# A change to a kernel

A Trainium2 kernel in raw Bass. Each change is traced through the code before it is run; then its result is given, and at the end why.

## The inputs

From the reference program:

~~~python
kernel_name = 'mk_gnn_resnorm_d2_gnn_r64_2f5480'
~~~

The reference program's inputs, by name, type and shape:

~~~text
x: float32 [50000, 128]
src: int32 [12500]
dst: int32 [12500]
edge_attr_128: float32 [12500, 128]
edge_type_8: int32 [12500]
L0_gnn_W_node: float32 [128, 128]
L0_gnn_b_node: float32 [128]
L0_gnn_W_edge: float32 [128, 128]
L0_gnn_b_edge: float32 [128]
L0_gnn_W_msg: float32 [128, 128]
L0_gnn_b_msg: float32 [128]
L1_gnn_W: float32 [2, 8, 128, 128]
L1_gnn_att_q: float32 [2, 128, 1]
L1_gnn_att_k: float32 [2, 128, 1]
L1_gnn_bias: float32 [2, 128]
~~~

## The kernel

This version passes the check below. Parts that the changes do not touch are left out, as marked.

~~~python
from contextlib import ExitStack
import concourse.bass as bass
from concourse import mybir
ALU = mybir.AluOpType
ACT = mybir.ActivationFunctionType
AX = mybir.AxisListType
F32 = mybir.dt.float32
BF16 = mybir.dt.bfloat16
I32 = mybir.dt.int32
U8 = mybir.dt.uint8
P = 128
EPS = 1e-5
SLOPE = 0.2
BIG = 1.0e30
SKIP = 1.0e6
G = 7
class Tally:
    def __init__(self, eng, sem):
        self.eng, self.sem, self.n = eng, sem, 0
    def of(self, ins):
        ins.then_inc(self.sem, 1)
        self.n += 1
        return ins
    def wait(self, n=None):
        self.eng.wait_ge(self.sem, self.n if n is None else n)
    def step(self, ins):
        self.of(ins)
        self.wait()
def graph_layers(nc, x, src, dst, ea, typ, w_node, b_node, w_edge, b_edge, w_msg, b_msg, w_rel, att_q,
                 att_k, bias, out):
    N, D = x.shape
    E = src.shape[0]
    R = w_rel.shape[1]
    TL = -(-E // P)
    NG = TL // G
    EP = P * TL
    QF, LAST = E // P, E % P
    GD = G * D
    HALVES = ((0, 512), (512, GD))
    SL = TL
    SC = SL // 2
    assert SL == 2 * SC
    FULL, REST = E // SL, E % SL
    assert D == P and TL % G == 0 and NG % 2 == 0 and QF == TL - 1 and 0 < LAST < P
    assert FULL == P - 1 and 0 < REST < SL
    BR = 10
    BC = N // P // BR
    BREM = N - BC * BR * P
    assert BREM <= P and (N // P) % BR == 0
    SLOTS = 3
    SQ = 4
    K_A = 3
    LT = NG - 1
    K_H = [K_A + LT, K_A + LT + 1 + 13]
    K_M = [K_H[0] + 1, K_H[1] + 3]
    K_E = [K_H[1], BC + 1]
    END = NG * (R - 1)
    TURN = [0] + [5 * g - 1 - max(0, g - NG + 3) for g in range(1, NG)]
    HA = 8
    N0 = (TURN[HA - 1] + 4, TURN[NG - 1] + 4)
    PIECES = 8
    STORE = [n + PIECES - 1 for n in N0]
    SUMS = [STORE[0] + o for o in (5, 8, 12, 16, 20, 23, 27, 30)]
    assert len(SUMS) == HA
    for g in range(HA, NG):
        SUMS.append(max(SUMS[-1] + 4, STORE[1] + 5, (g + 1) * (R - 1) + (4 if g < NG - 1 else 2)))
    SPARE = HA - 1
    SPREAD = [max(STORE[g >= HA], (g + 1) * (R - 1)) for g in range(NG - 1)]
    SPREAD.append(max(STORE[1], SUMS[SPARE]) + 1)
    REFILLS = [g for g in range(NG) if g != SPARE] + [SPARE]
    SLOTS_ALL = SUMS[-1] + 10
    assert STORE[1] < END
    CARRIES = ("keys", "turn", "turn", "max", None, "sum", "whole", None)
    GS = G + G % 2
    W = 2 * BR + 2 * GS
    XD, XS = 2 * BR, 2 * BR + GS
    assert BR % 2 == 0 and SQ % 2 == 0
    assert 0 < K_E[1] - K_M[1] < NG and SUMS[HA] > STORE[1] + 2
    x1_table = nc.dram_tensor("x1_table", (EP, D), F32).ap()
    h1_table = nc.dram_tensor("h1_table", (EP, D), F32).ap()
    typ_rows = nc.dram_tensor("typ_rows", (TL, P), U8).ap()
    same_rows = nc.dram_tensor("same_rows", (TL, P), U8).ap()
    alpha_rows = nc.dram_tensor("alpha_rows", (TL, P), F32).ap()
    with ExitStack() as ctx:
        def sb(name, shape, dt=F32):
            return ctx.enter_context(nc.sbuf_tensor(name, shape, dt))
        def sem(name):
            return ctx.enter_context(nc.semaphore(name))
        xs = sb("xs", [P, TL, D])
        ys = sb("ys", [P, TL, D])
        xd = sb("xd", [P, TL, D])
        work = sb("work", [P, 2, GD])
        stage = sb("stage", [P, SLOTS * BR * D])
        opT = sb("opT", [P, 2, GD])
        typB = sb("typB", [P, 2, GD], U8)
        sameB = sb("sameB", [P, 2, GD], U8)
        wr = sb("wr", [P, R, D])
        q8c = sb("q8c", [P, TL, R])
        q8r = sb("q8r", [TL, R, P])
        mixed = sb("mixed", [P, 2, P])
        identS = sb("identS", [P, P + 1 + R])
        carryF = sb("carryF", [TL, TL])
        carryB = sb("carryB", [TL, TL])
        relu_row = sb("relu_row", [P, 2, P])
        turn = sb("turn", [P, P + 1])
        far = sb("far", [1, TL])
        hotE = sb("hot_edges", [P, TL, R], U8)
        wqk = sb("wqk", [P, 2, 2 * R])
        qk = sb("qk", [P, 2, 2])
        bcol = sb("bcol", [P, 8])
        first = sb("first", [P, 2])
        tail = sb("tail", [P, 1])
        skip = sb("skip", [P, 1])
        keep = sb("keep", [TL, 2])
        epsc = sb("epsc", [P, 1])
        srcI = sb("srcI", [P, TL], I32)
        dstG = sb("dstG", [P, TL], I32)
        outI = sb("outI", [P, TL], I32)
        posI = sb("posI", [P, TL], I32)
        src1 = sb("src1", [P, TL])
        rcpC = sb("rcpC", [P, TL])
        same, nxt, pre, suf, gate, rcp, qR, t0, keyed = (sb("r_" + n, [TL, P]) for n in
                                                          ("same", "next", "pre", "suf", "gate", "rcp", "q", "t0", "keyed"))
        lg_a, fm_a, mx_a = (sb("r_" + n, [P, P]) for n in ("lg", "fm", "m"))
        colbf = sb("colbf", [P, 2, 2, SC + 1], BF16)
        st = sb("st", [P, 2, W, 3])
        sd = sb("sd", [P, 2, W])
        rs = sb("rs", [P, 2, W])
        nm = sb("nm", [P, 2, W])
        b_mean = sb("b_mean", [P, 1])
        junk = sb("junk", [P, SQ, D], U8)
        ps_y = ctx.enter_context(nc.psum_tensor("ps_y", [P, 2, 1024], F32))
        ps_t = ctx.enter_context(nc.psum_tensor("ps_t", [P, 1024], F32))
        ps_k = ctx.enter_context(nc.psum_tensor("ps_k", [P, 512], F32))
        ps_s = ctx.enter_context(nc.psum_tensor("ps_s", [P, 512], F32))
        ident = identS[:, 1:P + 1]
        identW = identS[:, 1:P + 1 + R]
        QW = P + R
        m_node, m_edge = mixed[:, 0, :], mixed[:, 1, :]
        hot = mixed[0:TL].rearrange("p a b -> p (a b)").bitcast(U8).rearrange("p (r e) -> p r e", e=P)
        lg, fm, mx = (a[0:TL, :] for a in (lg_a, fm_a, mx_a))
        lgC, fmC, mxC = (a[:, 0:TL] for a in (lg_a, fm_a, mx_a))
        k8c = opT[:, 1, 0:TL * R].rearrange("p (t r) -> p t r", r=R)
        kcol = opT[:, 1, TL * R:TL * R + TL]
        S0 = 6 * G
        def scr(n, width=1):
            return xd[:, S0 + n:S0 + n + width, :].rearrange("p a b -> p (a b)")
        srcR, typR, dstR, prevR, nextR = (scr(n)[0:TL, :].bitcast(I32) for n in range(5))
        dstS, aboveS, diffS, lowS = (scr(5 + n)[:, 0:SL].bitcast(I32) for n in range(4))
        srcF, dstF, outF = (scr(9 + n)[0:TL, :] for n in range(3))
        w_sm = scr(12, 3).rearrange("p (a b) -> p a b", a=3)
        w_mT = scr(15)
        diags = scr(16, 2)[0:TL, 0:2 * TL]
        spread = scr(18, 2)[0:TL, :]
        typ8, same8 = (scr(21 + n)[0:TL, 0:P // 4].bitcast(U8) for n in range(2))
        ones = scr(55)
        wT = xd[:, S0 + 23:S0 + 23 + 2 * R, :]
        w_all = xd[:, S0 + 23 + 2 * R:S0 + 23 + 4 * R, :]
        srcB = work[:, 0, :].bitcast(I32)
        stepT = work[:, 1, :].bitcast(BF16).rearrange("p (u e) -> p u e", u=2)
        hits = wr[:, 0:4, :].rearrange("p a b -> p (a b)").bitcast(BF16)[:, 0:G * SC].rearrange("p (t c) -> p t c", c=SC)
        def slot(c):
            b = c % SLOTS
            return stage[:, b * BR * D:(b + 1) * BR * D].rearrange("p (r d) -> p r d", d=D)
        def rows_of(c):
            return 1 if c == BC else BR
        def squared(k):
            return SQ if K_H[0] < k <= BC else 0
        def grp(t, g):
            return t[:, g * G:g * G + G, :]
        def cols_of(t, g):
            return grp(t, g).rearrange("p a b -> p (a b)")
        def grpc(t, g):
            return t[:, g * G:g * G + G]
        def masked(n):
            return work[:, n % 3, :] if n % 3 < 2 else opT[:, 0, :]
        def alpha_home(g):
            return cols_of(xs, SPARE if g == NG - 1 else g)
        def scored(t):
            o = t // 3 * 512 + t % 3 * QW
            return ps_t[:, o:o + QW]
        def scored_last(b):
            o = b * 512 + 3 * QW
            return ps_t[:, o:o + (P // 2, P // 2 + R)[b]]
        def back(t):
            return ps_s[:, t * P:(t + 1) * P] if t < 4 else ps_k[:, (t - 4) * P:(t - 3) * P]
        def wide(ap, n):
            return ap.unsqueeze(2).to_broadcast([ap.shape[0], ap.shape[1], n])
        def mid(ap, n):
            return ap.unsqueeze(1).to_broadcast([ap.shape[0], n, ap.shape[1]])
        src_in = sem("src_in"); idx_in = sem("idx_in"); par_in = sem("par_in"); w0_in = sem("w0_in"); w1_in = sem("w1_in")
        ea_in = [sem(f"ea_in{c}") for c in range(NG // 2)]
        flags_out = sem("flags_out"); srcB_in = sem("srcB_in")
        typB_in = [sem(f"typB_in{u}") for u in range(2)]
        sameB_in = [sem(f"sameB_in{u}") for u in range(2)]
        bulk_in = [sem(f"bulk_in{b}") for b in range(SLOTS)]
        bulk_out = [sem(f"bulk_out{b}") for b in range(SLOTS)]
        xs_in = [[sem(f"xs_in{j}{u}") for u in range(2)] for j in range(3)]
        xd_in = [sem(f"xd_in{u}") for u in range(2)]
        tab_out = [[sem(f"tab_out{j}{u}") for u in range(2)] for j in range(2)]
        rows_out = sem("rows_out")
        skips = sem("skips"); consts = sem("consts"); fills = sem("fills")
        src_f = sem("src_f"); src_T = sem("src_T"); src_r = sem("src_r"); flags_f = sem("flags_f")
        dst_f = sem("dst_f"); dst_T = sem("dst_T"); dst_r = sem("dst_r")
        diag_r = sem("diag_r"); diag_p = sem("diag_p"); deg_r = sem("deg_r"); deg_T = sem("deg_T")
        wmT_p = sem("wmT_p"); wmT_s = sem("wmT_s"); wrT_p = sem("wrT_p"); wrT_s = sem("wrT_s")
        bsum_r = sem("bsum_r"); mix_p = sem("mix_p"); mix_s = sem("mix_s"); c_r = sem("c_r")
        wqk_p = sem("wqk_p"); wqk_s = sem("wqk_s"); prol_d = sem("prol_d")
        pro = sem("dve_steps")
        b_sum = sem("b_sum"); b_sd = sem("b_sd"); b_rs = sem("b_rs"); b_norm1 = sem("b_norm1"); b_norm2 = sem("b_norm2")
        b_shift = sem("b_shift"); b_sq = sem("b_sq")
        p_step = sem("p_step"); p_row = sem("p_row"); p_ready = sem("p_ready")
        a_T = sem("a_T"); a_Ts = sem("a_Ts"); a_msg = sem("a_msg"); a_ys = sem("a_ys"); a_scan = sem("a_scan")
        a_norm = sem("a_norm")
        x_sum = sem("x_sum"); x_sd = sem("x_sd"); x_rs = sem("x_rs")
        x_T = sem("x_T"); x_used = sem("x_used")
        f_sum = sem("f_sum"); f_sd = sem("f_sd"); f_rs = sem("f_rs")
        f_rows = [sem(f"f_rows{j}") for j in range(3)]
        f_q = [sem(f"f_q{j}") for j in range(2)]; f_qs = [sem(f"f_qs{j}") for j in range(2)]
        q_T = sem("q_T"); q_used = sem("q_used")
        cy_in = sem("cy_in"); cy_ps = sem("cy_ps")
        w_diff = sem("w_diff")
        m_T = [sem(f"m_T{j}") for j in range(2)]; m_Ts = [sem(f"m_Ts{j}") for j in range(2)]
        m_mask = [sem(f"m_mask{j}") for j in range(2)]; m_used = [sem(f"m_used{j}") for j in range(2)]
        m_ys = [sem(f"m_ys{j}") for j in range(2)]
        k_s = [sem(f"k_s{j}") for j in range(2)]; k_c = [sem(f"k_c{j}") for j in range(2)]
        s_arg = [sem(f"s_arg{j}") for j in range(2)]; s_exp = [sem(f"s_exp{j}") for j in range(2)]
        s_alpha = [sem(f"s_alpha{j}") for j in range(2)]
        al_out = sem("al_out"); al_in = [sem(f"al_in{g}") for g in range(NG)]
        g_mul = [sem(f"g_mul{j}") for j in range(2)]
        g_scan = [sem(f"g_scan{j}") for j in range(2)]; g_act = [sem(f"g_act{j}") for j in range(2)]
        g_T = [sem(f"g_T{j}") for j in range(2)]; last_used = sem("last_used")
        refill = sem("refill")
        x_bulk = x[0:BC * BR * P].rearrange("(p r) d -> p r d", p=P)
        o_bulk = out[0:BC * BR * P].rearrange("(p r) d -> p r d", p=P)
        x1_rows = x1_table.rearrange("(t p) d -> p t d", p=P)
        h1_rows = h1_table.rearrange("(t p) d -> p t d", p=P)
        src_pad = src.unsqueeze(0)
        typ_flat = typ_rows.rearrange("t p -> (t p)").unsqueeze(0)
        same_flat = same_rows.rearrange("t p -> (t p)").unsqueeze(0)
        alpha_flat = alpha_rows.rearrange("t p -> (t p)").unsqueeze(0)
        Q16 = QF // 16 * 16
        BLOCKS = ((0, Q16), (Q16, QF))
        WHOLE = ((0, 112), (112, FULL))
        N_IDX = 4 + 3 + 3 + 3 + 3 + 2
        N_PAR = 15
        block = ctx.enter_context(nc.Block())
        @block.sync
        def _(sp):
            def load_rows(dest, v, s):
                for lo, hi in BLOCKS:
                    sp.dma_start(dest[lo:hi, :], v[lo * P:hi * P].rearrange("(t p) -> t p", p=P)).then_inc(s, 16)
                sp.dma_start(dest[QF:TL, 0:LAST], v[QF * P:E].unsqueeze(0)).then_inc(s, 16)
            def src_spread(g):
                if (g + 1) * GD <= E:
                    sp.dma_start(srcB, src_pad[:, g * GD:(g + 1) * GD].to_broadcast([P, GD])).then_inc(srcB_in, 16)
                    return
                real = E - g * GD
                sp.dma_start(srcB[:, 0:real], src_pad[:, g * GD:E].to_broadcast([P, real])).then_inc(srcB_in, 16)
                sp.dma_start(srcB[:, real:GD], src_pad[:, 0:GD - real].to_broadcast([P, GD - real])).then_inc(srcB_in, 16)
            def same_spread(n):
                g = n % NG
                sp.dma_start(sameB[:, n % 2, :], same_flat[:, g * GD:(g + 1) * GD].to_broadcast([P, GD])).then_inc(sameB_in[n % 2], 16)
            def typ_spread(n):
                g = n % NG
                sp.dma_start(typB[:, n % 2, :], typ_flat[:, g * GD:(g + 1) * GD].to_broadcast([P, GD])).then_inc(typB_in[n % 2], 16)
            def edges(c):
                t0_, t1_ = 2 * c * G, min(2 * (c + 1) * G, QF)
                sp.dma_start(ys[:, t0_:t1_, :], ea[t0_ * P:t1_ * P].rearrange("(t p) d -> p t d", p=P)).then_inc(ea_in[c], 16)
                if t1_ == QF:
                    sp.dma_start(ys[0:LAST, QF, :], ea[QF * P:E]).then_inc(ea_in[c], 16)
                    sp.dma_start(ys[LAST:P, QF, :], ea[0:P - LAST]).then_inc(ea_in[c], 16)
            def bulk_step(k):
                b = (k - 1) % SLOTS
                sp.wait_ge(b_norm2, k)
                sp.dma_start(o_bulk[:, (k - 1) * BR:k * BR, :], slot(b)).then_inc(bulk_out[b], 16)
                if k + SLOTS - 1 > BC:
                    return
                sp.wait_ge(bulk_out[b], 16 * ((k - 1) // SLOTS + 1))
                if k + SLOTS - 1 == BC:
                    sp.dma_start(slot(b)[0:BREM, 0, :], x[BC * BR * P:N]).then_inc(bulk_in[b], 16)
                    return
                c = k + SLOTS - 1
                sp.dma_start(slot(b), x_bulk[:, c * BR:(c + 1) * BR, :]).then_inc(bulk_in[b], 16)
# ... lines 285 to 320 left out
            for g in range(NG + 1):
                if 0 < g < NG - 1:
                    sp.wait_ge(p_step, g + 1)
                    src_spread(g + 1)
                if g % 2 and g // 2 + 2 < NG // 2:
                    edges(g // 2 + 2)
                if g < NG:
# ... lines 328 to 338 left out
            def alpha_store(j, half):
                sp.wait_ge(s_alpha[j], half + 1)
                if half:
                    for g in range(HA):
                        sp.wait_ge(al_in[g], 16 * (j + 1))
                    sp.dma_start(alpha_rows, lg).then_inc(al_out, 16)
                else:
                    sp.dma_start(alpha_rows[0:HA * G, :], lg[0:HA * G, :]).then_inc(al_out, 16)
                sp.wait_ge(al_out, 16 * (2 * j + half + 1))
            def alpha_spread(j, g):
                if g < NG - 1:
                    sp.wait_ge(m_used[j], (g + 1) * (R - 1))
                else:
                    sp.wait_ge(g_mul[j], SPARE + 1)
                sp.dma_start(alpha_home(g), alpha_flat[:, g * GD:(g + 1) * GD].to_broadcast([P, GD])).then_inc(al_in[g], 16)
            def sums_step(j, g):
                sp.wait_ge(g_scan[j], g + 1)
                n = (1 + j) * NG + g + 2
                if n < 3 * NG:
                    same_spread(n)
            def h1_store(g):
                sp.wait_ge(f_rows[1], g + 1)
                sp.dma_start(grp(h1_rows, g), grp(ys, g)).then_inc(tab_out[1][g % 2], 16)
            for j in range(2):
                for k in range(K_H[j], K_M[j] - 1):
                    bulk_step(k)
                for n in range(SLOTS_ALL):
                    g, r = n // (R - 1), n % (R - 1) + 1
                    if r == 2 and K_M[j] + g <= K_E[j]:
                        bulk_step(K_M[j] + g - 1)
                    if n in STORE:
                        alpha_store(j, STORE.index(n))
                    for s in range(NG):
                        if SPREAD[s] == n:
                            alpha_spread(j, s)
                        if SUMS[s] == n:
                            sums_step(j, s)
                        if j == 0 and SUMS[s] + 4 == n:
                            h1_store(s)
                    if g < NG and r == R - 1:
                        m = j * NG + g + 2
                        if m < 2 * NG:
                            sp.wait_ge(m_mask[j], (g + 1) * (R - 1))
                            typ_spread(m)
                        if j == 1 and K_M[j] + g == K_E[j]:
                            sp.wait_ge(b_norm2, BC + 1)
                            sp.dma_start(out[BC * BR * P:N], slot(BC)[0:BREM, 0, :]).then_inc(bulk_out[BC % SLOTS], 16)
                    if j == 0 and n == END:
                        sp.wait_ge(m_used[0], END)
                        sp.dma_start(wr[:], w_rel[1].rearrange("r f g -> f r g")).then_inc(w1_in, 16)
        @block.gpsimd
        def _(pool):
# ... lines 391 to 405 left out
            def gather(g, buf, table, idx, sems, bound=None, first=None):
                u = g % 2
                if g >= 2:
                    pool.wait_ge(sems[u], 16 * G * (g // 2))
                for t in range(g * G, g * G + G):
                    if first is not None:
                        behind(g, first + t - g * G)
                    extra = {} if bound is None else dict(bounds_check=bound, oob_is_err=False)
                    nc.gpsimd.indirect_dma_start(
                        out=buf[:, t, :], out_offset=None, in_=table,
                        in_offset=bass.IndirectOffsetOnAxis(ap=idx[:, t:t + 1], axis=0), **extra).then_inc(sems[u], 16)
            def behind(g, n):
# ... lines 418 to 434 left out
                elif i < 1:
                    return
                elif n == 0:
                    pool.wait_ge(a_T, 3 * i + 2)
# ... lines 439 to 449 left out
            for g in range(NG):
# ... lines 451 to 457 left out
                elif g == 1:
                    pool.wait_ge(a_ys, 1)
                if g * G + G > S0 and (g - 1) * G + G <= S0:
                    pool.wait_ge(prol_d, 1)
                    pool.wait_ge(flags_out, 32)
# ... lines 463 to 465 left out
            for j in range(2):
# ... lines 467 to 469 left out
                for g in range(NG):
                    pool.wait_ge((a_norm, refill)[j], g + 1 if j == 0 else REFILLS.index(g) + 1)
                    gather(g, xs, (x1_table, h1_table)[j], posI, xs_in[j + 1], EP - 1)
            for b in range(SLOTS):
# ... lines 474 to 484 left out
        def _(pe):
# ... lines 486 to 505 left out
            def carry_product(mat, rhs, n):
                uses[0] += 1
                pe.wait_ge(cy_in, uses[0])
                pe.matmul(ps_s[0:TL, 0:n], mat[:], rhs, start=True, stop=True).then_inc(cy_ps, 1)
            def carry_turn():
                uses[0] += 1
                pe.wait_ge(cy_in, uses[0])
                pe.transpose(ps_s[:, 0:P], turn[:, 0:P], ident).then_inc(cy_ps, 1)
# ... lines 514 to 518 left out
            def turn_group(buf, g):
                pe.wait_ge(a_Ts, turned[0])
                for t in range(g * G, g * G + G):
                    mm = pe.transpose(ps_t[:, (t - g * G) * P:(t - g * G + 1) * P], buf[:, t, :], ident)
                mm.then_inc(a_T, 1)
                turned[0] += 1
            def query_scores(j, g, ready, n):
                pe.wait_ge(ready, n)
                if g:
                    pe.wait_ge(f_qs[j], g)
                for t in range(G):
                    mm = pe.matmul(ps_k[:, 3 * P + t * R:3 * P + (t + 1) * R], ys[:, g * G + t, :], wqk[:, 0, j * R:(j + 1) * R],
                                   start=True, stop=True)
                mm.then_inc(f_q[j], 1)
            def positions(g):
                pe.wait_ge(p_step, g + 1)
                for t in range(G):
                    o = ps_y[:, 1, t * P:t * P + SC + 1]
                    for u in range(2):
                        for w in range(2):
                            mm = pe.matmul(o, stepT[:, u, t * P:(t + 1) * P], colbf[:, w, u, :],
                                           start=(u == w == 0), stop=(u == w == 1))
                mm.then_inc(p_row, 1)
            def turn_xs(g):
                pe.wait_ge(xs_in[0][g % 2], (g // 2 + 1) * (16 * G))
                turn_group(xs, g)
            def messages(g):
                if g % 2 == 0:
                    pe.wait_ge(ea_in[g // 2], 16 if g < NG - 2 else 48)
                turn_group(ys, g)
                pe.wait_ge(a_Ts, turned[0])
                if g:
                    pe.wait_ge(a_ys, g)
                for lo, hi in HALVES:
                    pe.matmul(ps_y[:, 0, lo:hi], m_node, opT[:, 0, lo:hi], start=True, stop=False)
                    mm = pe.matmul(ps_y[:, 0, lo:hi], m_edge, opT[:, 1, lo:hi], start=False, stop=True)
                mm.then_inc(a_msg, 1)
            for a in range(2 * R):
                mm = pe.matmul(ps_k[:, 2 * a:2 * a + 2], wT[:, a, :], qk[:, a // R, :], start=True, stop=True)
            mm.then_inc(wqk_p, 1)
            def rows_scores(g):
                pe.wait_ge(f_rows[0], g + 1)
                turn_group(xd, g)
                pe.wait_ge(x_used, min(g + 2, NG))
                query_scores(0, g, a_Ts, turned[0])
# ... lines 564 to 592 left out
            def ps_t_free(*until):
                for s_, n in held[0]:
                    pe.wait_ge(s_, n)
                held[0] = until
            def layer(j):
                def turn_rows(g):
                    pe.wait_ge(xs_in[j + 1][g % 2], (g // 2 + 1) * (16 * G))
                    ps_t_free((m_Ts[j], g + 1))
                    for t in range(G):
                        mm = pe.transpose(ps_t[:, t * P:(t + 1) * P], xs[:, g * G + t, :], ident)
                    mm.then_inc(m_T[j], 1)
                def back_rows(g):
                    pe.wait_ge(g_act[j], g + 1)
                    if j == 0:
                        ps_t_free((f_rows[1], g + 1), (f_qs[1], g + 1))
                    else:
                        ps_t_free((last_used, g + 1))
                    for t in range(G):
                        row = ys[:, g * G + t, :]
                        if j == 0 and t < G - 1:
                            pe.matmul(scored(t), row, identW, start=True, stop=True)
                        elif j == 0:
                            pe.matmul(scored_last(0), row, identW[:, 0:P // 2], start=True, stop=True)
                            mm = pe.matmul(scored_last(1), row, identW[:, P // 2:QW], start=True, stop=True)
                        else:
                            mm = pe.transpose(ps_t[:, t * P:(t + 1) * P], ys[:, g * G + t, :], ident)
                    mm.then_inc(g_T[j], 1)
# ... lines 620 to 633 left out
                def key_scores(g):
                    pe.wait_ge(m_Ts[j], g + 1)
                    if g:
                        pe.wait_ge(k_c[j], g)
                    for t in range(G):
                        mm = pe.matmul(ps_k[:, t * R:(t + 1) * R], xs[:, g * G + t, :], wqk[:, 1, j * R:(j + 1) * R],
                                       start=True, stop=True)
                    mm.then_inc(k_s[j], 1)
                def product(g, r, n):
# ... lines 643 to 645 left out
                    for lo, hi in HALVES:
                        if r and lo:
                            for half in range(2):
                                if N0[half] <= n < STORE[half]:
                                    carry(n - N0[half])
                        rows = masked(n)[:, lo:hi] if r else cols_of(xs, g)[:, lo:hi]
                        mm = pe.matmul(ps_y[:, u, lo:hi], wr[:, r, :], rows, start=(r == 0), stop=(r == R - 1))
                    if r:
                        mm.then_inc(m_used[j], 1)
                pe.wait_ge(f_qs[j], NG)
                for r in range(R):
# ... lines 657 to 660 left out
                for n in range(SLOTS_ALL):
                    g, r = n // (R - 1), n % (R - 1) + 1
                    if n < END:
                        if r == 1:
                            if g == 1:
                                pe.wait_ge(q_used, j + 1)
                                carry_product(carryB, q8r[:, :, 0], R)
                            pe.wait_ge(m_Ts[j], g + 1)
                            if g >= 2:
# ... lines 670 to 672 left out
                    for s in range(NG):
                        if TURN[s] + 2 == n:
                            key_scores(s)
                        if s and TURN[s] == n:
                            turn_rows(s)
                        if SUMS[s] + 2 == n:
# ... lines 679 to 687 left out
        def _(act):
            a = nc.scalar
            def copy(o, i_):
                return a.activation(o, i_, ACT.Copy)
            def out_of_psum(o, i_, producer, n, done):
                act.wait_ge(producer, n)
                copy(o, i_).then_inc(done, 1)
# ... lines 695 to 714 left out
            def root(k, lo, hi):
                h = k % 2
                return a.activation(sd[:, h, lo:hi], st[:, h, lo:hi, 2], ACT.Sqrt, bias=epsc[:, 0:1], scale=1.0 / D)
            def bulk_norm(k, half, rows=range(BR)):
                h, c, done = k % 2, k - half, (b_norm1, b_norm2)[half]
                for r in rows[:max(0, rows_of(c) - rows[0])]:
                    n, row = half * BR + r, slot(c)[:, r, :]
                    if half and r >= BR - squared(k):
                        ins = a.activation(row, row, ACT.Identity, scale=rs[:, h, n:n + 1])
                    else:
                        ins = a.activation(row, row, ACT.Identity, bias=nm[:, h, n:n + 1], scale=rs[:, h, n:n + 1])
                    if r == rows_of(c) - 1:
                        ins.then_inc(done, 1)
            def bulk_squares(k):
                act.wait_ge(b_shift, k - K_H[0])
                for r in range(BR - SQ, BR):
                    ins = a.activation(junk[:, r - BR + SQ, :], slot(k - 1)[:, r, :], ACT.Square,
                                       accum_out=st[:, k % 2, BR + r, 2:3])
                ins.then_inc(b_sq, 1)
            def bulk_root(k, first=True):
                act.wait_ge(b_sum, k + 1)
                if squared(k):
                    act.wait_ge(b_sq, k - K_H[0])
                root(k, 0 if first else BR, 2 * BR).then_inc(b_sd, 1)
            def bulk_step(k, first=True):
                if squared(k):
                    bulk_squares(k)
                bulk_root(k, first)
                act.wait_ge(b_rs, k + 1)
                if first and k >= K_H[0]:
                    bulk_norm(k, 0)
                bulk_norm(k, 1)
            def norm_rows(buf, g, h, o, done, each=False):
                for t in range(G):
                    ins = a.activation(buf[:, g * G + t, :], buf[:, g * G + t, :], ACT.Identity,
                                       bias=nm[:, h, o + t:o + t + 1], scale=rs[:, h, o + t:o + t + 1])
                    if each or t == G - 1:
                        ins.then_inc(done, 1)
            def query_scores_out(j, g):
                out_of_psum(grp(q8c, g), ps_k[:, 3 * P:3 * P + G * R].rearrange("p (t r) -> p t r", r=R), f_q[j], g + 1, f_qs[j])
            turned = [0]
            def turned_out(o):
                turned[0] += 1
                out_of_psum(o, ps_t[:, 0:GD], a_T, turned[0], a_Ts)
            def messages_out(g):
                act.wait_ge(a_msg, g + 1)
                a.activation(cols_of(ys, g), ps_y[:, 0, 0:GD], ACT.Identity, bias=bcol[:, 4:5]).then_inc(a_ys, 1)
            act.wait_ge(wqk_p, 1)
            act.wait_ge(consts, 6)
            copy(identS[:, P + 1:P + 1 + R], ps_k[:, 2 * R:4 * R].rearrange("p (a c) -> p c a", c=2)[:, 0, :])
            copy(wqk[:], ps_k[:, 0:4 * R].rearrange("p (a c) -> p c a", c=2)).then_inc(wqk_s, 1)
            act.wait_ge(c_r, 1)
            turned_out(opT[:, 0, :])
            act.wait_ge(b_sum, 1)
            root(0, 0, BR).then_inc(b_sd, 1)
            turned_out(opT[:, 1, :])
            messages_out(0)
            for k in range(1, K_A):
                bulk_step(k)
            for g in range(LT):
# ... lines 775 to 778 left out
                act.wait_ge(a_msg, g + 1)
                turned_out(opT[:, 0, :])
                if g:
                    act.wait_ge(b_rs, k + 1)
                    bulk_norm(k, 1, range(BR // 2))
                turned_out(opT[:, 1, :])
                if g:
                    norm_rows(xd, g - 1, h, XD, f_rows[0])
# ... lines 787 to 809 left out
            for j in range(2):
                def rows_T(g):
                    out_of_psum(cols_of(xs, g), ps_t[:, 0:GD], m_T[j], g + 1, m_Ts[j])
                def keys_out(g):
                    out_of_psum(grp(k8c, g), ps_k[:, 0:G * R].rearrange("p (t r) -> p t r", r=R), k_s[j], g + 1, k_c[j])
                def products_out(g):
                    out_of_psum(cols_of(ys, g), ps_y[:, g % 2, 0:GD], m_used[j], (g + 1) * (R - 1), m_ys[j])
                for k in range(K_H[j], K_M[j] - 1):
                    bulk_step(k)
                def relu_sums(g):
                    act.wait_ge(g_scan[j], g + 1)
                    a.activation(cols_of(ys, g), cols_of(ys, g), ACT.Relu, bias=bcol[:, 5 + j:6 + j]).then_inc(g_act[j], 1)
                def fill(g):
                    copy(grp(xs, g), mid(relu_row[:, 0, :], G)).then_inc(refill, 1)
                def h1_out(g):
                    act.wait_ge(g_T[0], g + 1)
                    rows, six = ys[:, g * G:g * G + G - 1, :], slice(g * G, g * G + G - 1)
                    banks = ps_t[:].rearrange("p (b c) -> p b c", b=2)
                    both = banks[:, :, 0:3 * QW].rearrange("p b (t c) -> p b t c", c=QW)
                    copy(rows.rearrange("p (b t) d -> p b t d", b=2), both[:, :, :, 0:P])
                    copy(ys[:, g * G + G - 1, :].rearrange("p (b d) -> p b d", b=2),
                         banks[:, :, 3 * QW:3 * QW + P // 2]).then_inc(f_rows[1], 1)
                    copy(q8c[:, six, :].rearrange("p (b t) r -> p b t r", b=2), both[:, :, :, P:QW])
                    copy(q8c[:, g * G + G - 1, :], scored_last(1)[:, P // 2:]).then_inc(f_qs[1], 1)
                def last_norm(g):
                    act.wait_ge(f_sum, g + 1)
                    root(g, XD, XD + G).then_inc(f_sd, 1)
                    act.wait_ge(f_rs, g + 1)
                    norm_rows(xd, g, g % 2, XD, f_rows[2], each=g == NG - 1)
# ... lines 839 to 846 left out
                for n in range(SLOTS_ALL):
                    g, r = n // (R - 1), n % (R - 1) + 1
                    k = K_M[j] + g
                    for half in range(2):
                        if n == N0[half] + 3:
# ... lines 852 to 855 left out
                            ins.then_inc(s_exp[j], 1)
                    if k <= K_E[j] and r == 1:
                        bulk_norm(k - 1, 1, range(BR // 2, BR))
                    if k < K_E[j] and r == 3 and squared(k):
                        bulk_squares(k)
                    if k < K_E[j] and r == 4:
                        bulk_root(k)
                    if k < K_E[j] and r == 6:
                        act.wait_ge(b_rs, k + 1)
                        bulk_norm(k, 0)
                    if k < K_E[j] and r == 7:
                        bulk_norm(k, 1, range(BR // 2))
                    for s in range(NG):
                        if TURN[s] + 2 == n:
                            keys_out(s)
                        if s and TURN[s] == n:
                            rows_T(s)
                        if SUMS[s] == n:
                            relu_sums(s)
                        if j == 0 and SUMS[s] + 3 == n:
                            h1_out(s)
                            if s not in (SPARE, NG - 1):
                                fill(s)
                        if j == 1 and SUMS[s] + 6 == n:
                            last_norm(s)
                    if j == 1 and r == 3 and k == K_E[j]:
                        bulk_step(BC + 1, first=False)
                    if n < END and r == R - 1:
                        products_out(g)
                if j == 0:
# ... lines 886 to 889 left out
        def _(dve):
            v = nc.vector
            T = Tally(dve, pro)
            STT, TT, TS = v.scalar_tensor_tensor, v.tensor_tensor, v.tensor_scalar
# ... lines 894 to 929 left out
            def spread_steps(g):
                dve.wait_ge(srcB_in, 16 * (g + 1 if g < NG - 1 else g + 2))
                T.of(TS(stepT[:, 0, :], srcB, first[:, 0:1], None, ALU.is_ge))
                T.wait()
                TS(stepT[:, 1, :], srcB, first[:, 1:2], None, ALU.is_ge).then_inc(p_step, 1)
# ... lines 935 to 946 left out
            def hand_over():
                uses[0] += 1
                dve.sem_inc(cy_in, 1)
            def take():
                dve.wait_ge(cy_ps, uses[0])
            def carried():
                hand_over()
                take()
# ... lines 955 to 972 left out
            def scales(k, lo, hi):
                T.step(v.reciprocal(rs[:, k % 2, lo:hi], sd[:, k % 2, lo:hi]))
                if hi == 2 * BR:
                    hi -= squared(k)
                return STT(nm[:, k % 2, lo:hi], st[:, k % 2, lo:hi, 1], -1.0, rs[:, k % 2, lo:hi], ALU.mult, ALU.mult)
            def pair_stats(h, o, rows):
                both = rows.rearrange("p a d -> p d a")
                return v.bn_stats(st[:, h, o:o + 2, :].rearrange("p a c -> p (a c)"), both)
            def single_stats(h, o, row):
                twice = row.unsqueeze(2).to_broadcast([P, D, 2])
                return v.bn_stats(st[:, h, o:o + 2, :].rearrange("p a c -> p (a c)"), twice)
            def bulk_first(k, pairs=range(BR // 2)):
                dve.wait_ge(bulk_in[k % SLOTS], 16 * (k // SLOTS + 1))
                if k == BC:
                    if 0 in pairs:
                        T.of(single_stats(k % 2, 0, slot(k)[:, 0, :]))
                    return
                for r in pairs:
                    T.of(pair_stats(k % 2, 2 * r, slot(k)[:, 2 * r:2 * r + 2, :]))
            def bulk_shift(k):
                if k <= K_H[0]:
                    for r in range(BR):
                        row = slot(k - 1)[:, r, :]
                        T.of(STT(row, row, rs[:, (k - 1) % 2, r:r + 1], relu_row[:, 1, :], ALU.mult, ALU.add))
                    return
                dve.wait_ge(b_norm1, k - K_H[0])
                rows = slot(k - 1)[:, 0:rows_of(k - 1), :]
                TT(rows, rows, mid(relu_row[:, 1, :], rows_of(k - 1)), ALU.add).then_inc(b_shift, 1)
            def bulk_second(k, pairs=range(BR // 2)):
                for r in pairs:
                    if r == 0:
                        if k <= K_H[0]:
                            T.wait()
                        else:
                            dve.wait_ge(b_shift, k - K_H[0])
                    if k - 1 == BC:
                        T.of(single_stats(k % 2, BR, slot(k - 1)[:, 0, :]))
                        return
                    if 2 * r < BR - squared(k):
                        T.of(pair_stats(k % 2, BR + 2 * r, slot(k - 1)[:, 2 * r:2 * r + 2, :]))
            def bulk_sums():
                T.wait()
                dve.sem_inc(b_sum, 1)
            def bulk_scales(k, lo=0, hi=2 * BR):
                dve.wait_ge(b_sd, k + 1)
                scales(k, lo, hi).then_inc(b_rs, 1)
            def bulk_step(k, first=True):
                if first:
                    bulk_first(k)
                bulk_shift(k)
                bulk_second(k)
                bulk_sums()
                bulk_scales(k, 0 if first else BR)
            def bulk_piece(n, k):
                if 0 < n < 3:
                    bulk_first(k, range((n - 1) * 3, min(n * 3, BR // 2)))
                elif n == 3:
                    bulk_shift(k)
                elif n == 4:
                    bulk_second(k)
                    bulk_sums()
                elif n == 6:
                    bulk_scales(k)
            def row_stats(buf, g, h, o):
                for t in range(0, G - 1, 2):
                    T.of(pair_stats(h, o + t, buf[:, g * G + t:g * G + t + 2, :]))
                if G % 2:
                    T.of(single_stats(h, o + G - 1, buf[:, g * G + G - 1, :]))
# ... lines 1041 to 1054 left out
            def running_sums(g, n, done):
                dve.wait_ge(sameB_in[n % 2], 16 * (n // 2 + 1))
                ins = scan(cols_of(ys, g), sameB[:, n % 2, :], cols_of(ys, g), tail[:, 0:1] if g else 0.0, ALU.mult, ALU.add)
                if g < NG - 1:
                    T.step(ins)
                    ins = v.tensor_copy(tail[:], ys[:, g * G + G - 1, P - 1:P])
                ins.then_inc(done, 1)
# ... lines 1062 to 1066 left out
            for g in range(NG):
# ... lines 1068 to 1083 left out
                if g < LT:
                    search(g, lambda n: bulk_shift(k) if n == 0 else bulk_second(k, range((n - 1) * 2, min(n * 2, BR // 2))))
                    bulk_sums()
                    spread_steps(g + 1)
                    dve.wait_ge(b_sd, k + 1)
                    scales(k, 0, W).then_inc(b_rs, 1)
            def last_x1(n):
                if n == 1:
                    dve.wait_ge(x_sd, 1)
                    scales(K_A + LT, XD, W).then_inc(x_rs, 1)
# ... lines 1094 to 1104 left out
            for r in range(R):
                T.of(TS(hotE[:, :, r], ps_s[:, 0:TL], float(r), None, ALU.is_equal))
            for j in range(2):
                bulk_step(K_H[j])
                dve.wait_ge((w0_in, w1_in)[j], 16)
                T.step(TT(wr[:, 1:R, :], wr[:, 1:R, :], mid(wr[:, 0, :], R - 1), ALU.subtract))
                dve.sem_inc(w_diff, 1)
                T.step(TS(t0[:], nxt[:], -1.0, 1.0, ALU.mult, ALU.add))
                dve.wait_ge(q_T, j + 1)
                T.step(TT(q8r[:], ps_y[0:TL, 1, :].rearrange("p (r e) -> p r e", e=P), mid(t0[:], R), ALU.mult))
                dve.sem_inc(q_used, 1)
                for r in range(R):
                    T.of(scan(q8r[:, r, ::-1], nxt[:, ::-1], q8r[:, r, ::-1], 0.0, ALU.mult, ALU.add))
                T.wait()
                hand_over()
                for k in range(K_H[j] + 1, K_M[j]):
                    bulk_step(k)
                def own_queries():
                    take()
                    for r in range(R):
                        T.of(STT(q8r[:, r, :], suf[:], ps_s[0:TL, r:r + 1], q8r[:, r, :], ALU.mult, ALU.add))
                    T.wait()
                    T.step(TT(q8r[:], q8r[:], hot[:], ALU.mult))
                    T.step(v.tensor_reduce(qR[:], q8r[:].rearrange("p r e -> p e r"), AX.X, ALU.add))
                def chain(p, half):
                    if p == 0:
                        lo, hi = (HA, NG) if half else (0, HA)
                        own = slice(lo * G, hi * G)
                        if not half:
                            T.of(v.memset(kcol[:, HA * G:TL], 0.0))
                        dve.wait_ge(k_c[j], hi)
                        T.step(TT(k8c[:, own, :], k8c[:, own, :], hotE[:, own, :], ALU.mult))
                        T.step(v.tensor_reduce(kcol[:, own], k8c[:, own, :], AX.X, ALU.add))
                        hand_over()
                    elif p == 1:
                        take()
                        if half:
                            dve.wait_ge(al_out, 16 * (2 * j + 1))
                        T.step(TT(keyed[:], qR[:], ps_s[0:TL, 0:P], ALU.add))
                        T.step(STT(lg, keyed[:], SLOPE, keyed[:], ALU.mult, ALU.max))
                        if not half:
                            dve.wait_ge(skips, 1)
                            T.step(TS(lg, lg, skip[0:TL, 0:1], None, ALU.add))
                        T.step(scan(fm, gate[:], lg, -BIG, ALU.add, ALU.max))
                        T.step(v.tensor_copy(turn[0:TL, 0:1], fm[:, P - 1:P]))
                        hand_over()
                    elif p == 2:
                        take()
                        T.of(scan(turn[0:1, 1:TL + 1], far[0:1, :], ps_s[0:1, 0:TL], -BIG, ALU.add, ALU.max))
                        T.step(v.memset(turn[0:1, 0:1], -BIG))
                        hand_over()
                    elif p == 3:
                        take()
                        T.step(v.tensor_copy(mx[:, 0:1], ps_s[0:TL, 0:1]))
                        T.step(scan(fm, gate[:], lg, mx[:, 0:1], ALU.add, ALU.max))
                        T.step(TT(t0[:], nxt[:], fm, ALU.mult))
                        T.step(TT(t0[:], fm, t0[:], ALU.subtract))
                        T.step(scan(mx[:, ::-1], nxt[:, ::-1], t0[:, ::-1], 0.0, ALU.mult, ALU.add))
                        hand_over()
                    elif p == 4:
                        take()
                        T.step(STT(mx, suf[:], ps_s[0:TL, 0:1], mx, ALU.mult, ALU.add))
                        if half:
                            T.of(TT(keep[:, 0:1], keep[:, 0:1], mx[:, P - 1:P], ALU.subtract))
                        else:
                            T.of(v.tensor_copy(keep[:, 0:1], mx[:, P - 1:P]))
                        T.step(TT(lg, lg, mx, ALU.subtract))
                        dve.sem_inc(s_arg[j], 1)
                    elif p == 5:
                        dve.wait_ge(s_exp[j], half + 1)
                        T.step(scan(fm, same[:], lg, 0.0, ALU.mult, ALU.add))
                        hand_over()
                    elif p == 6:
                        take()
                        T.step(STT(fm, pre[:], ps_s[0:TL, 0:1], fm, ALU.mult, ALU.add))
                        T.step(TT(t0[:], nxt[:], fm, ALU.mult))
                        T.step(TT(t0[:], fm, t0[:], ALU.subtract))
                        T.step(scan(rcp[:, ::-1], nxt[:, ::-1], t0[:, ::-1], 0.0, ALU.mult, ALU.add))
                        hand_over()
                    elif p == 7:
                        take()
                        T.step(STT(rcp[:], suf[:], ps_s[0:TL, 0:1], rcp[:], ALU.mult, ALU.add))
                        T.step(TS(rcp[:], rcp[:], 1e-16, None, ALU.add))
                        if not half:
                            T.step(v.tensor_copy(keep[:, 1:2], rcp[:, P - 1:P]))
                        T.step(v.reciprocal(rcp[:], rcp[:]))
                        T.step(TT(lg, lg, rcp[:], ALU.mult))
                        dve.sem_inc(s_alpha[j], 1)
                def own_part():
                    T.step(TT(keep[:, 1:2], keep[:, 1:2], rcp[:, P - 1:P], ALU.mult))
                    T.step(TT(keep[:, 1:2], keep[:, 1:2], keep[:, 0:1], ALU.mult))
                    hand_over()
                def weighted(g):
                    if g == HA:
                        take()
                        T.step(TT(tail[:], tail[:], ps_s[:, 0:1], ALU.mult))
                    dve.wait_ge(m_ys[j], g + 1)
                    dve.wait_ge(al_in[g], 16 * (j + 1))
                    TT(cols_of(ys, g), alpha_home(g), cols_of(ys, g), ALU.mult).then_inc(g_mul[j], 1)
                    dve.wait_ge(g_mul[j], g + 1)
                    running_sums(g, (1 + j) * NG + g, g_scan[j])
                def last_rows(g):
                    dve.wait_ge(g_T[1], g + 1)
                    T.step(TT(cols_of(xd, g), ps_t[:, 0:GD], cols_of(xd, g), ALU.add))
                    dve.sem_inc(last_used, 1)
                    row_stats(xd, g, g % 2, XD)
                    T.wait()
                    dve.sem_inc(f_sum, 1)
                def last_scales(g):
                    dve.wait_ge(f_sd, g + 1)
                    scales(g, XD, XD + G).then_inc(f_rs, 1)
                for n in range(SLOTS_ALL):
                    g, r = n // (R - 1), n % (R - 1) + 1
                    if n < END:
                        k = K_M[j] + g
                        m = j * NG + g
                        piece = bulk_piece if k < K_E[j] else lambda n, k: None
                        if r == 1:
                            dve.wait_ge(m_Ts[j], g + 1)
                            dve.wait_ge(typB_in[m % 2], 16 * (m // 2 + 1))
                            piece(0, k)
                        if n >= 3:
                            dve.wait_ge(m_used[j], n - 2)
                        STT(masked(n), typB[:, m % 2, :], float(r), cols_of(xs, g),
                            ALU.is_equal, ALU.mult).then_inc(m_mask[j], 1)
                        piece(r, k)
                    for half in range(2):
                        if N0[half] <= n <= STORE[half]:
                            chain(n - N0[half], half)
                    if n == STORE[1] + 1:
                        own_part()
                    for s in range(NG):
                        if SUMS[s] == n:
                            weighted(s)
                        if j == 1 and SUMS[s] + 6 == n:
                            last_rows(s)
                        if j == 1 and SUMS[s] + 7 == n:
                            last_scales(s)
                    if n == 3 * (R - 1) - 1:
                        own_queries()
                    if j == 1 and n < END and r == 3 and K_M[j] + g == K_E[j]:
                        bulk_step(BC + 1, first=False)
_INS = ['x', 'src', 'dst', 'edge_attr_128', 'edge_type_8', 'L0_gnn_W_node', 'L0_gnn_b_node', 'L0_gnn_W_edge',
        'L0_gnn_b_edge', 'L0_gnn_W_msg', 'L0_gnn_b_msg', 'L1_gnn_W', 'L1_gnn_att_q', 'L1_gnn_att_k', 'L1_gnn_bias']
def kernel(**inputs):
    import numpy as np
    import concourse.bacc as bacc
    from concourse.bass_utils import run_bass_kernel_spmd
    nc = bacc.Bacc("TRN2", target_bir_lowering=False, num_devices=1)
    arrays, args = {}, []
    for name in _INS:
        a = np.ascontiguousarray(inputs[name])
        arrays[f"in_{name}"] = a
        args.append(nc.dram_tensor(f"in_{name}", a.shape, mybir.dt.from_np(a.dtype), kind="ExternalInput").ap())
    args.append(nc.dram_tensor("out_0", inputs["x"].shape, F32, kind="ExternalOutput").ap())
    graph_layers(nc, *args)
    r = run_bass_kernel_spmd(nc, [arrays], core_ids=[0])
    return r.results[0]["out_0"]
~~~

## The check

Each version is built for the chip and then run in the instruction-level simulator with its race detector on. The run must end, and the outputs must be finite and agree with the reference within bounds. A version can fail by a data race, a semaphore race, a deadlock, NaN or inf, wrong values, a read of memory that it has not written, or a refusal by the build. The simulator fills memory that was never written with NaN and refuses most reads of bytes that still belong to an earlier tile.

## Change 1, to the kernel above

~~~diff
--- before.py
+++ after.py
@@ -96,7 +96,7 @@
         sameB = sb("sameB", [P, 2, GD], U8)
         wr = sb("wr", [P, R, D])
         q8c = sb("q8c", [P, TL, R])
-        q8r = sb("q8r", [TL, R, P])
+        q8_home = sb("q8r", [P, R, P])
         mixed = sb("mixed", [P, 2, P])
         identS = sb("identS", [P, P + 1 + R])
         carryF = sb("carryF", [TL, TL])
@@ -140,6 +140,7 @@
         hot = mixed[0:TL].rearrange("p a b -> p (a b)").bitcast(U8).rearrange("p (r e) -> p r e", e=P)
         lg, fm, mx = (a[0:TL, :] for a in (lg_a, fm_a, mx_a))
         lgC, fmC, mxC = (a[:, 0:TL] for a in (lg_a, fm_a, mx_a))
+        q8r = q8_home[0:TL]
         k8c = opT[:, 1, 0:TL * R].rearrange("p (t r) -> p t r", r=R)
         kcol = opT[:, 1, TL * R:TL * R + TL]
         S0 = 6 * G
@@ -172,8 +173,16 @@
             return grp(t, g).rearrange("p a b -> p (a b)")
         def grpc(t, g):
             return t[:, g * G:g * G + G]
+        FOUR = 3 * (R - 1) + 3
+        assert FOUR % 12 == 0
         def masked(n):
-            return work[:, n % 3, :] if n % 3 < 2 else opT[:, 0, :]
+            u = n % (3 if n < FOUR else 4)
+            return (work[:, 0, :], work[:, 1, :], opT[:, 0, :],
+                    q8_home[:].rearrange("p r e -> p (r e)")[:, 0:GD])[u]
+        def freed(n):
+            if n < FOUR + 3:
+                return n - 2
+            return 0 if n == FOUR + 3 else n - 3
         def alpha_home(g):
             return cols_of(xs, SPARE if g == NG - 1 else g)
         def scored(t):
@@ -1223,8 +1232,8 @@
                             dve.wait_ge(m_Ts[j], g + 1)
                             dve.wait_ge(typB_in[m % 2], 16 * (m // 2 + 1))
                             piece(0, k)
-                        if n >= 3:
-                            dve.wait_ge(m_used[j], n - 2)
+                        if n >= 3 and freed(n):
+                            dve.wait_ge(m_used[j], freed(n))
                         STT(masked(n), typB[:, m % 2, :], float(r), cols_of(xs, g),
                             ALU.is_equal, ALU.mult).then_inc(m_mask[j], 1)
                         piece(r, k)
~~~

### Trace

1. The diff, in order.
 - Hunk 1: the SBUF tensor named "q8r" changes from `[TL, R, P]` to `q8_home`, `[P, R, P]`.
 - Hunk 2: `q8r = q8_home[0:TL]` becomes a view.
 - Hunk 3: adds `FOUR`, an assert, a `masked(n)` with a fourth slot in `q8_home` from `n >= FOUR`, and `freed(n)`.
 - Hunk 4: the Vector wait on `m_used[j]` takes `freed(n)` and is skipped where that is 0.

2. Sizes. `hot` views `mixed[0:TL]`, 2*128*4 = 1024 bytes, as `(r e)` with e=128, so R = 8 and R-1 = 7. The scratch view `scr(55)` needs index 42+55 = 97, and `TL % 7 == 0` with NG even gives TL = 98 as the smallest size, so NG = 14 and END = 98. FOUR = 3*7+3 = 24, and 24 % 12 = 0, so the assert holds. `GD` = 896, and a `q8_home` row holds 1024 floats, so `[:, 0:GD]` lies inside it.

3. Space. The row is 8*128*4 = 4096 bytes per partition before and after, and a tensor with fewer partitions already reserves its bytes on all 128. No growth.

4. Does the view serve every printed use of `q8r`? The uses are `q8r[:]`, `q8r[:, :, 0]`, `q8r[:, r, ::-1]`, `q8r[:, r, :]` and `q8r[:].rearrange(...)`. The view `mx` is made the same way, by slicing a tensor, and takes `mx[:, ::-1]`; `mixed[0:TL]` takes rearrange. Partitions 0 to 97 start at 0, so the carry matmul's operand is the same as before. The view is accepted.

5. Slot map by hand.
 - n=21, 22, 23: u = 0, 1, 2 under modulo 3.
 - n=24, 25, 26: u = 0, 1, 2 under modulo 4.
 - n=27: u = 3, the first use of `q8_home`. n=28: u = 0.
 - n=95: u = 3, its last use. n=97: u = 1.

6. Does each wait cover the previous user? `m_used[j]` rises by one per product with r > 0, on its last matmul; value v means products 0 to v-1 are complete, since matmuls complete in program order, as the Trainium skill's TensorE page states.
 - n=3: freed 1, slot 0 last used at n=0, covered.
 - n=24: freed 22, slot 0 last used at 21, covered. n=26: freed 24, slot 2 last used at 23, covered.
 - n=27: freed 0, no wait; slot 3 has no earlier product in this layer.
 - n=28: freed 25, slot 0 last used at 24. n=31: freed 28, slot 3 last used at 27. n=97: freed 94, slot 1 last used at 93. All exact.

7. The product reads `masked(n)[:, lo:hi]` through the same function, so both engines pick the same slot for the same n. Its wait lies in omitted lines of `product`; the diff leaves them, and `m_mask[j]` still rises once per n. The STT writes all 128 partitions and 896 columns of slot 3 before the inc, and the halves (0,512) and (512,896) read only those. No unwritten byte is met.

8. Is the query data dead when n=27 overwrites it? Within a layer `q8r` is written by the TT from `ps_y`, then by scans, read by `carry_product(carryB, q8r[:, :, 0], R)` on TensorE at g == 1, r == 1 (n=7), and used by `own_queries()` at `n == 3 * (R - 1) - 1` = 20. That function starts with `take()`, a wait for `cy_ps` on the matmul's completion, and no chain hand-over intervenes: TURN[7] = 34, so N0[0] = 38. Its last reader is `T.step(v.tensor_reduce(qR[:], ...))`, which waits for its own completion. Seven slots later the overwrite comes. `chain` uses only `qR`. The query rows are dead.

9. The other direction: layer 1 rewrites `q8r` with `T.step(TT(q8r[:], ps_y...))`. Could TensorE still read slot 3 of layer 0, product 95? In layer 0 Vector runs `weighted(13)`, which waits `m_ys[0]` to reach 14; ScalarE raises that in `products_out(13)` only after `m_used[0]` reached 98. So product 95 is finished before layer 1 starts on Vector. The same chain covers slots 0 to 2 at layer 1's n = 0, 1, 2, which have no wait. Vector's own layer-0 mask writes there are ordered too, since the products consumed them.

10. Does layer 1 overwrite live queries? The sequence repeats: own_queries at n=20, slot 3 at n=27. The semaphore `m_used[1]` is a separate one. Nothing differs.

11. Was the dropped wait, or the one-step looser one, carrying another ordering?
 - typB: reloaded after `m_mask[j]` reaches (g+1)*7, which counts Vector's masks, untouched.
 - xs: `alpha_spread` waits `m_used` = (g+1)*7, so all products of g, and hence their masks, are complete.
 - xs(SPARE) for g = 13 is reloaded after `g_mul` reaches 8, which follows `m_ys` 8, hence all masks of group 7.
 - ys in `weighted`: waits `m_ys` directly.
 - k8c and kcol in opT[:,1]: ordered by `k_c` and `cy_in`/`cy_ps`, a different half from opT[:,0].
 - Chain temporaries: handed over by `cy_in`/`cy_ps`, `s_exp`, `al_out`.
 Printed consumers have their own waits.

12. Could a cycle of waits appear? Every changed wait asks for an equal or smaller value at the same program point, and none is added. Anything the old schedule could satisfy is still satisfiable. `m_used[j]` has TensorE as its only incrementer, so a smaller threshold is met by the same ordered increments, with no second source.

13. Operand legality: the STT writes an SBUF F32 output starting at partition 0, with inputs typB and xs also at partition 0, so the Vector page's rule on two inputs in different quadrants is not touched. TensorE reads the slot as a moving operand of at most 512 columns in SBUF. Both are the forms used for `work`. Names `FOUR`, `freed` and `masked` rest on R and GD, defined earlier.

14. Weighing. The riskiest new access is the mask write into `q8_home` at n=27 without a wait. It is closed by the `take()` and the final `T.step` of `own_queries()` at n=20, and on the return by `weighted(13)` waiting on `m_ys`. The omitted lines of `product`, `layer` and the prologue could hold another `q8r` user, which is the remaining doubt. The forecast is a pass.

Verdict before the run: it passes the check (chance of passing: 92 in 100).

### Result

The version failed with a data race.

~~~text
RaceCondition: Single-core race (core 0)
READ(tail) without proper synchronization with prior op WRITE(tail) which is DVE instruction #1054, but this READ is only synchronized with DVE instructions through #1053.
Prior Instruction I-8439 : DVE TensorCopy wait:S[dve_steps]>=894 out=[dt.float32@tail_set:[[1, 128], [1, 1]]] in=[dt.float32@ys_set+7167:[[12544, 128], [1, 1]]]  update:S[g_scan0]++1
Current Instruction I-8460 : DVE TensorTensor wait:S[cy_ps]>=16 out=[dt.float32@tail_set:[[1, 128], [1, 1]]] in=[dt.float32@tail_set:[[1, 128], [1, 1]], dt.float32@ps_s_set:[[512, 128], [1, 1]]] op=AluOpType.mult  update:S[dve_steps]++1
~~~

## Trying a fix

The message pairs Vector's copy I-8439 (#1054, writing `tail`, raising g_scan0) with multiply I-8460 in `weighted`'s `g == HA` branch, which waits only `cy_ps` >= 16. HA is 8. The copy belongs to group 7 at SUMS[7] = 75, the multiply to group 8 at SUMS[8] = 79. The `take()` answers `own_part()` at n = 74, before the copy. Formerly `m_used` >= 77 at n = 79 implied product 76, hence mask 76, issued after the copy. `freed(79)` = 76 reaches only mask 75, issued before it: hunk 4 removed that incidental ordering. Other groups wait `g_mul` before reading `tail`. The repair must order this multiply after the copy; a wait on `g_scan[j]` for HA does so directly in both layers and keeps the fourth slot. No second printed place shows the slip.

~~~diff
--- before.py
+++ after.py
@@ -1206,4 +1206,5 @@
                 def weighted(g):
                     if g == HA:
+                        dve.wait_ge(g_scan[j], g)
                         take()
                         T.step(TT(tail[:], tail[:], ps_s[:, 0:1], ALU.mult))
~~~

`g_scan[j]` rises once per group, so 8 means that groups 0 to 7, including the tail copy, are complete; the increment precedes the wait in Vector's order, so no deadlock arises. Only Vector raises it, and later increments follow the wait. The remaining risk is another ordering once carried by the looser `m_used` wait in left-out lines; the printed Vector steps have their own waits, so a pass is likely. Chance of passing: 90 in 100.

The patched version passed the check.

The run confirms that the added wait cures the fault for the check; the patched version was not run on a chip. The wait names the copy's own increment, so it adds no more order than needed, and it keeps the fourth slot and the looser mask waits. The wait of product 76 for mask 76 stands in left-out lines of `product`; that product reads the mask's output on another engine, and the kernel passed the race check, so such an order must be there.

## Why change 1 failed

The deciding rule is the one that the message applies: a Vector read must be synchronized, by a wait or an explicit drain, with the write or with a later compute instruction of the writing engine, even when both are on one engine. Before the change a round trip through TensorE protected `tail`, by way of the mask waits. Four masks run between copy and read. The Trainium skill's VectorE page reports that one intervening Vector op removed the stale read in its measurements.

On a chip. Only the checker objects to this; by the code and the pages no harm to the result on a chip follows (not run).

The trace in hindsight. Step 11 asked the right question, whether the loosened wait carried another ordering, but listed typB, xs, ys, the key columns and the chain temporaries, and closed with "Printed consumers have their own waits." `tail` was never visited. Its multiply in `weighted` is a printed consumer with no wait for the copy, so that closing sentence is false.

The printed code showed otherwise. `running_sums` ends with `ins = v.tensor_copy(tail[:], ...)` and `ins.then_inc(done, 1)`, not a `T.step`, and in the failing version no printed Vector line waits on `g_scan` before the `tail` multiply. Evaluating `SUMS` and `freed` at that point would have shown the round trip stopping one mask short.

Step 6 checked the thresholds only for slot reuse, so its "All exact" is true but incomplete. Step 14 ranked the `q8_home` write as the riskiest access, which inherits the omission. The slot, query and layer checks in steps 5 and 8 to 10 agree with the printed code.

To carry over. When a wait is dropped or its threshold lowered, list the accesses that only the old wait covered, small carried values such as `tail` included. For each, check that every later access after the wait that conflicts with it, on the same engine or another, is still ordered by some remaining path.
